# A change to a kernel

A Trainium2 kernel in raw Bass. Each change is traced through the code before it is run; then its result is given, and at the end why.

## The inputs

From the reference program:

~~~python
kernel_name = 'mk_gps_d1_gnn_r8_83e2a5'
~~~

The reference program's inputs, by name, type and shape:

~~~text
x: float32 [12500, 256]
src: int32 [200000]
dst: int32 [200000]
edge_weight: float32 [200000]
L0_gnn_weight: float32 [256, 256]
L0_mix_Wq: float32 [256, 256]
L0_mix_bq: float32 [256]
L0_mix_Wk: float32 [256, 256]
L0_mix_bk: float32 [256]
L0_mix_Wv: float32 [256, 256]
L0_mix_bv: float32 [256]
L0_mix_Wo: float32 [256, 256]
L0_mix_bo: float32 [256]
L0_mix_W1: float32 [256, 1024]
L0_mix_b1: float32 [1024]
L0_mix_W2: float32 [1024, 256]
L0_mix_b2: float32 [256]
L0_mix_ln1_g: float32 [256]
L0_mix_ln1_b: float32 [256]
L0_mix_ln2_g: float32 [256]
L0_mix_ln2_b: float32 [256]
L0_ffn_sW1: float32 [256, 256]
L0_ffn_sb1: float32 [256]
L0_ffn_sW2: float32 [256, 128]
L0_ffn_sb2: float32 [128]
L0_ffn_sW3: float32 [128, 256]
L0_ffn_sb3: float32 [256]
L0_ffn_eW1: float32 [4, 256, 128]
L0_ffn_eb1: float32 [4, 128]
L0_ffn_eW2: float32 [4, 128, 64]
L0_ffn_eb2: float32 [4, 64]
L0_ffn_eW3: float32 [4, 64, 256]
L0_ffn_eb3: float32 [4, 256]
L0_ffn_gW: float32 [256, 4]
L0_ffn_gb: float32 [4]
~~~

## The kernel

This version passes the check below. Parts that the changes do not touch are left out, as marked.

~~~python
from contextlib import ExitStack
import concourse.bass as bass
from concourse import mybir
ALU = mybir.AluOpType
ACT = mybir.ActivationFunctionType
AX = mybir.AxisListType
F32, BF16, I32 = mybir.dt.float32, mybir.dt.bfloat16, mybir.dt.int32
N, D, E = 12500, 256, 200000
T = 125
NT = N // T
P = 128
H2 = D // P
HEADS, DH = 8, 32
HPH = P // DH
FF = 1024
FC = FF // P
NE, EH2 = 4, 64
LN_EPS = 1e-5
KVW = P + HPH
COLS = E // T
RB, ST = 10, 4
SUPER = RB * ST
SUPERS = COLS // SUPER
BLOCKS = COLS // RB
CAP = 36
RW = 2
ROW = CAP * RW
MARK = 256.0
LOW = 7
CH = 17
AHEAD = 6
ENDS = (4, 8, 12, 17)
SPAN = 10
SLOTS = CH * P
REGION = SLOTS + 64
RECORDS = NT * REGION
ZEROS = REGION * RW // 4
TURN_A = 5
TURNS_A = NT // TURN_A
PER_TURN = 2 * ST
SPREAD = (2, 2, 2, 1, 1)
BODY = 4
TURNS = NT // BODY
A_FRONT, A_STEPS = 25, 25
B_STEPS, B_FRONT, B_BACK = 72, 10, 8
ROUTE_STEPS, ROUTE_FRONT, JOIN_STEPS, NORM_STEPS, DECODE_STEPS = 15, 5, 6, 12, 3
assert SUPERS == 2 * TURNS_A and RB == 2 * TURN_A and sum(SPREAD) == PER_TURN and COLS * T == E
assert RECORDS < 1 << 24 and NT * T == N
class Steps:
    def __init__(self, engine, sem, base=0):
        self.engine, self.sem, self.base, self.n = engine, sem, base, 0
    def issue(self, instruction):
        self.n += 1
        instruction.then_inc(self.sem, 1)
    def settle(self):
        self.engine.wait_ge(self.sem, self.base + self.n)
    def then(self, instruction):
        self.issue(instruction)
        self.settle()
def build(nc, x, src, dst, edge_weight, Wg, Wq, bq, Wk, bk, Wv, bv, Wo, bo, W1, b1, W2, b2, g1, be1, g2, be2,
          sW1, sb1, sW2, sb2, sW3, sb3, eW1, eb1, eW2, eb2, eW3, eb3, gW, gb, out):
    ctx = ExitStack()
    with ctx:
        def sb(name, shape, dt=F32):
            return ctx.enter_context(nc.sbuf_tensor(name, shape, dt))
        def sem(name):
            return ctx.enter_context(nc.semaphore(name))
        def sems(name, n):
            return [sem(f"{name}{i}") for i in range(n)]
        banks = [ctx.enter_context(nc.psum_tensor(f"bank{i}", [P, 512], F32)) for i in range(8)]
        support_d = nc.dram_tensor("support_rows", [N, D], F32, kind="Internal").ap()
        xn_d = nc.dram_tensor("xn_rows", [N, D], F32, kind="Internal").ap()
        q_d = nc.dram_tensor("q_phi", [NT, P, H2 * T], F32, kind="Internal").ap()
        table_d = nc.dram_tensor("edge_table", [RECORDS, RW], F32, kind="Internal").ap()
        wg = sb("wg", [P, H2, D])
        wq, wk, wv, wo = (sb(n, [P, H2, D]) for n in ("wq", "wk", "wv", "wo"))
        w1 = sb("w1", [P, H2, FF])
        w2 = sb("w2", [P, FC, D])
        sw1 = sb("sw1", [P, H2, D])
        sw2 = sb("sw2", [P, H2, P])
        sw3 = sb("sw3", [P, D])
        ew1 = sb("ew1", [P, H2, NE, P])
        ew2 = sb("ew2", [P, NE, EH2])
        ew3 = sb("ew3", [EH2 + 1, NE, D])
        gw = sb("gw", [P, H2, NE])
        bqc, b1c = sb("bqc", [P, H2]), sb("b1c", [P, FC])
        sb1c, sb2c = sb("sb1c", [P, H2]), sb("sb2c", [P, 1])
        eb1c, eb2c = sb("eb1c", [P, NE]), sb("eb2c", [EH2, NE])
        rows = {n: sb(n, [T, D]) for n in ("bkr", "bvr", "bor", "g1r", "be1r", "b2r", "g2r", "be2r", "sb3r")}
        gbr = sb("gbr", [T, NE])
        ident = sb("ident", [P, P])
        iota_n = sb("iota_n", [P, T])
        iota_s = sb("iota_s", [T, CAP])
        ones_b = sb("ones_b", [T, P], BF16)
        ones_c = sb("ones_c", [P, 1])
        before = sb("before", [T, T], BF16)
        upto = sb("upto", [T, T], BF16)
        iota_b = sb("iota_b", [T, NT], BF16)
        tiebreak = sb("tiebreak", [T, NE, NE])
        kvb = sb("kvb", [P, H2, KVW])
        late_i = sb("late", [T, 1], I32)
        zero_b = sb("zero_b", [T, P], BF16)
        eps = sb("eps", [T, 1])
        acc = sb("acc", [T, NT, D])
        WORK = 54 * 1024 // 4
        work = sb("work", [P, WORK])
        acc_flat = acc[:, :, :].rearrange("p a b -> p (a b)")
        w1_flat = w1[:, :, :].rearrange("p a b -> p (a b)")
        top = [0]
        def carve(shape, dt=F32, memory=work):
            words = 1
            for s in shape[1:]:
                words *= s
            words = words if dt != BF16 else -(-words // 2)
            a = memory[0:shape[0], top[0]:top[0] + words]
            top[0] += words
            assert top[0] <= memory.shape[1], top[0]
            if dt != F32:
                a = a.bitcast(dt)
            if len(shape) > 2:
                names = "abcd"[:len(shape) - 1]
                a = a.rearrange(f"p ({' '.join(names)}) -> p {' '.join(names)}",
                                **{k: s for k, s in zip(names, shape[1:])})
            return a
        src_i, dst_i = (carve([T, COLS], I32) for _ in range(2))
        wgt, grp, rel = (carve([T, COLS]) for _ in range(3))
        iota_i = carve([T, P], I32)
        top[0] = 0
        rec = carve([T, COLS, RW], F32, acc_flat)
        grp_b = carve([T, COLS], BF16, acc_flat)
        hot = [[carve([T, RB, ST, NT], BF16, acc_flat) for _ in range(2)] for _ in range(2)]
        slot = [[carve([T, RB, ST], F32, acc_flat) for _ in range(2)] for _ in range(2)]
        hot_f = [carve([T, RB, NT], F32, acc_flat) for _ in range(2)]
        place = carve([T, RB, CAP], F32, acc_flat)
        packed = [carve([T, RB, ROW + 1], F32, acc_flat) for _ in range(2)]
        stage = [carve([NT, ROW + 1], F32, acc_flat) for _ in range(4)]
        row_i = [carve([NT, 1], I32, acc_flat) for _ in range(PER_TURN)]
        xt, xn = ([carve([T, D], F32, acc_flat) for _ in range(TURN_A)] for _ in range(2))
        sup = [carve([T, D], F32, acc_flat) for _ in range(2)]
        stats6, mean_var = carve([T, TURN_A, 6], F32, acc_flat), carve([T, TURN_A, 2], F32, acc_flat)
        var4, rstd4, t4 = (carve([T, TURN_A], F32, acc_flat) for _ in range(3))
        kb, ke, kr, kphi = (carve([T, D], F32, acc_flat) for _ in range(4))
        vt = carve([T, H2, P + 1], F32, acc_flat)
        zeros = carve([NT, ZEROS], F32, acc_flat)
        region_i, full_i = (carve([NT, 1], I32, acc_flat) for _ in range(2))
        most = carve([NT, 4], F32, acc_flat)
        top[0] = 0
        qe, qr = (carve([P, H2 * T]) for _ in range(2))
        xnT = [carve([P, H2 * T]) for _ in range(2)]
        qphi = [carve([P, H2 * T]) for _ in range(2)]
        top[0] = 0
        ln, ln2 = carve([T, 16]), carve([T, 16])
        qT = [carve([P, H2 * T]) for _ in range(BODY)]
        xr = [carve([T, D]) for _ in range(BODY)]
        xo = [carve([T, D]) for _ in range(BODY)]
        zr = carve([T, H2, HPH])
        at = carve([T, D])
        atT, x1T = carve([P, H2 * T]), carve([P, H2 * T])
        r1 = carve([T, D])
        x1 = [carve([T, D]) for _ in range(2)]
        r2 = carve([T, D])
        hT = carve([P, FC, T])
        top[0] = 0
        rowbuf = [[carve([P, D]) for _ in range(CH)] for _ in range(2)]
        onehot = [carve([P, T]) for _ in range(CH)]
        recs = [carve([P, CH, RW]) for _ in range(2)]
        pair_i, rel_i = carve([P, CH], I32), carve([P, CH], I32)
        gidx = [carve([P, CH], I32) for _ in range(2)]
        rel_f = [carve([P, CH]) for _ in range(2)]
        xs = [carve([T, D]) for _ in range(2)]
        yn = carve([T, D])
        s2T = carve([P, T])
        lne = carve([T, 16])
        logit, soft, chosen, rank4 = (carve([T, NE]) for _ in range(4))
        beats, ties = carve([T, NE, NE]), carve([T, NE, NE])
        gstat = carve([T, 4])
        gwt = [carve([T, NE]) for _ in range(2)]
        top[0] = 0
        res = [carve([T, D], F32, w1_flat) for _ in range(2)]
        yT = carve([P, H2 * T], F32, w1_flat)
        s1T = carve([P, H2, T], F32, w1_flat)
        e1T = carve([P, NE, T], F32, w1_flat)
        top[0] = 0
        w2_flat = w2[:, :, :].rearrange("p a b -> p (a b)")
        e2T = carve([EH2 + 1, NE, T], F32, w2_flat)
        top[0] = 0
        all_src, all_dst = (carve([T, COLS], I32) for _ in range(2))
        all_w = carve([T, COLS])
        wide = carve([T, SPAN * T])
        wide_hot = carve([T, SPAN * T])
        edge_row = carve([T, D])
        edge_i, edge_w, edge_f, edge_s = carve([T, 1], I32), carve([T, 1]), carve([T, 1]), carve([T, NT // SPAN])
        span_o = carve([T, NT // SPAN])
        assert top[0] <= 2 * CH * D
        gate = sem("gate")
        loads, made, pool_step, edges_in = sem("loads"), sem("made"), sem("pool_step"), sem("edges_in")
        dve_step, cleared = sem("dve_step"), sem("cleared")
        hot_made, rank_ps, rank_read = sems("hot_made", 2), sems("rank_ps", 2), sems("rank_read", 2)
        place_made, packed_made, cast_made, placed, staged = (sem(n) for n in (
            "place_made", "packed_made", "cast_made", "placed", "staged"))
        row_made, scattered, pool_go = sem("row_made"), sem("scattered"), sem("pool_go")
        late_step, late_ps, late_ready, flag_step = (sem(n) for n in (
            "late_step", "late_ps", "late_ready", "flag_step"))
        x_in = sems("x_in", TURN_A)
        a_step, xn_made, xT_ps, xnT_made = (sem(n) for n in ("a_step", "xn_made", "xT_ps", "xnT_made"))
        sup_ps, kv_ps, q_ps, sup_read, kv_read = (sem(n) for n in (
            "sup_ps", "kv_ps", "q_ps", "sup_read", "kv_read"))
        kb_made, ke_made, qe_made, kphi_made, qphi_made, kv_added = (sem(n) for n in (
            "kb_made", "ke_made", "qe_made", "kphi_made", "qphi_made", "kv_added"))
        xn_stored = sems("xn_stored", TURN_A)
        sup_stored, q_stored = sems("sup_stored", 2), sems("q_stored", 2)
        mix_in = sems("mix_in", BODY)
        sums_open, kvb_made, mix_used, b_step = sem("sums_open"), sem("kvb_made"), sem("mix_used"), sem("b_step")
        at_ps, at_made, atT_ps, atT_made, wo_ps, r1_made, x1_made, x1T_ps, x1T_made, h_ps, h_made, ff_ps, ff_read = (
            sem(n) for n in ("at_ps", "at_made", "atT_ps", "atT_made", "wo_ps", "r1_made", "x1_made", "x1T_ps",
                             "x1T_made", "h_ps", "h_made", "ff_ps", "ff_read"))
        var1_made, std1_made, var2_made, std2_made = (sem(n) for n in ("var1_made", "std1_made", "var2_made", "std2_made"))
# ... lines 218 to 229 left out
        def moments(steps, dve, source, stats):
            steps.then(dve.bn_stats(stats[:, 0:6], source))
            dve.sem_inc(gate, 1)
            steps.then(dve.bn_aggr(stats[:, 6:8], stats[:, 0:6]))
# ... lines 234 to 246 left out
        MAGIC = 12582912.0
        with nc.Block() as block:
            @block.sync
            def _(sp):
                for a, d in ((src_i, src), (dst_i, dst), (wgt, edge_weight)):
                    sp.dma_start(a, d.rearrange("(p c) -> p c", p=T)).then_inc(edges_in, 16)
                for a, d in blocks + broadcasts:
                    sp.dma_start(a, d).then_inc(loads, 16)
                with nc.allow_non_contiguous_dma(reason="bias columns, once"):
                    for a, d in columns:
                        sp.dma_start(a, d).then_inc(loads, 16)
                for s, n in ((rank_read[0], 1), (rank_read[1], 1), (kphi_made, 1), (qphi_made, 1), (sup_read, 1),
                             (kv_read, 1), (kv_added, 1), (sup_stored[0], 16), (sup_stored[1], 16), (q_stored[0], 16),
                             (q_stored[1], 16), (mix_used, BODY), (ff_read, 1), (chunk_ps, 2 * CH), (agg_read, 2),
                             (l3_read, 1), (l2_made, 1), (gate_read, 1), (out_stored[0], 16), (out_stored[1], 16),
                             (yT_ps, 1), (place_made, 1), (row_made, 1), (late_step, 1), (wide_read, 1)):
                    sp.sem_inc(s, n)
                for j in range(TURN_A):
                    sp.sem_inc(xn_stored[j], 16)
                sp.wait_ge(loads, 16 * n_loads)
            @block.gpsimd
            def _(pool):
                pool.memset(zeros, 0.0).then_inc(made, 1)
                pool.iota(iota_i, pattern=[[1, P]], base=0, channel_multiplier=0).then_inc(made, 1)
                pool.iota(region_i, pattern=[[1, 1]], base=0, channel_multiplier=REGION).then_inc(made, 1)
                pool.iota(full_i, pattern=[[1, 1]], base=SLOTS + 1, channel_multiplier=REGION).then_inc(made, 1)
                pool.wait_ge(made, 4)
                table_rows = table_d.rearrange("(p c) w -> p (c w)", p=NT)
                for k in range(4):
                    pool.dma_start(table_rows[:, k * ZEROS:(k + 1) * ZEROS], zeros).then_inc(cleared if k else scattered, 16)
                pool.iota(iota_n[:, :], pattern=[[1, T]], base=0, channel_multiplier=0,
                          allow_small_or_imprecise_dtypes=True).then_inc(pool_step, 1)
                pool.iota(iota_s[:, :], pattern=[[1, CAP]], base=int(MARK), channel_multiplier=0,
                          allow_small_or_imprecise_dtypes=True).then_inc(pool_step, 1)
                pool.memset(kvb[:, :, :], 0.0).then_inc(pool_step, 1)
                pool.memset(ident[:, :], 0.0).then_inc(pool_step, 1)
                pool.memset(ones_b[:, :], 1.0).then_inc(pool_step, 1)
                pool.memset(ones_c[:, :], 1.0).then_inc(pool_step, 1)
                pool.memset(zero_b[:, :], 0.0).then_inc(pool_step, 1)
                pool.memset(tiebreak[:, :, :], 1.0).then_inc(pool_step, 1)
                for k in range(2):
                    pool.memset(packed[k], 1.0).then_inc(pool_step, 1)
                pool.memset(eps[:, :], LN_EPS).then_inc(pool_step, 1)
                pool.wait_ge(pool_step, 11)
                pool.affine_select(out=ident[:, :], in_=ident[:, :], compare_op=ALU.not_equal, fill=1.0, base=0,
                                   pattern=[[-1, P]], channel_multiplier=1).then_inc(pool_step, 1)
                pool.affine_select(out=before[:, :], in_=ones_b[:, 0:T], compare_op=ALU.is_gt, fill=0.0, base=0,
                                   pattern=[[1, T]], channel_multiplier=-1).then_inc(pool_step, 1)
                pool.affine_select(out=upto[:, :], in_=ones_b[:, 0:T], compare_op=ALU.is_ge, fill=0.0, base=0,
                                   pattern=[[-1, T]], channel_multiplier=1).then_inc(pool_step, 1)
                pool.affine_select(out=tiebreak[:, :, :], in_=tiebreak[:, :, :], compare_op=ALU.is_gt, fill=0.0,
                                   base=0, pattern=[[1, NE], [-1, NE]], channel_multiplier=0).then_inc(pool_step, 1)
                pool.wait_ge(pool_step, 15)
                pool.affine_select(out=before[:, :], in_=before[:, :], compare_op=ALU.not_equal, fill=MARK, base=0,
                                   pattern=[[-1, T]], channel_multiplier=1).then_inc(pool_step, 1)
                pool.affine_select(out=upto[:, :], in_=upto[:, :], compare_op=ALU.not_equal, fill=1.0 - MARK, base=0,
                                   pattern=[[-1, T]], channel_multiplier=1).then_inc(pool_step, 1)
                pool.wait_ge(pool_step, 17)
                pool.wait_ge(scattered, 16)
                pool.wait_ge(cleared, 48)
            @block.vector
            def _(dve):
                s = Steps(dve, dve_step)
                dve.wait_ge(made, 4)
                s.issue(dve.tensor_copy(iota_b[:, :], iota_i[:, 0:NT]))
                s.issue(dve.tensor_copy(row_i[0], region_i))
                s.issue(dve.memset(most, 0.0))
                dve.wait_ge(edges_in, 48)
                s.then(dve.tensor_scalar(grp, src_i, -float(T // 2), 1.0 / T, ALU.add, ALU.mult))
                s.then(dve.tensor_scalar(grp, grp, MAGIC, None, ALU.add))
                s.then(dve.tensor_scalar(grp, grp, -MAGIC, None, ALU.add))
                s.issue(dve.tensor_copy(grp_b, grp))
                s.then(dve.scalar_tensor_tensor(rel, grp, -float(T), src_i, ALU.mult, ALU.add))
                s.issue(dve.scalar_tensor_tensor(rec[:, :, 0], dst_i, float(1 << LOW), rel, ALU.mult, ALU.add))
                s.then(dve.tensor_copy(rec[:, :, 1], wgt))
# ... lines 322 to 334 left out
        with nc.Block() as block:
            @block.sync
            def _(sp):
                def turn(a, u, packs=True, last=False):
                    i = 2 * a + u
                    for j in range(TURN_A):
                        t = TURN_A * i + j
                        sp.wait_ge(xn_made, t + 1)
                        sp.dma_start(xn_d[bass.ds(t * T, T), :], xn[j]).then_inc(xn_stored[j], 16)
                        if not last:
                            sp.dma_start(xt[j], x[bass.ds((t + TURN_A) * T, T), :]).then_inc(x_in[j], 16)
                    for j in range(TURN_A):
                        t, v = TURN_A * i + j, (TURN_A * u + j) % 2
                        sp.wait_ge(sup_read, t + 2)
                        sp.dma_start(support_d[bass.ds(t * T, T), :], sup[v]).then_inc(sup_stored[v], 16)
                        sp.wait_ge(qphi_made, t + 2)
                        sp.dma_start(q_d[bass.ds(t, 1)].rearrange("t p c -> (t p) c"), qphi[v]).then_inc(q_stored[v], 16)
                for j in range(TURN_A):
                    sp.dma_start(xt[j], x[j * T:(j + 1) * T, :]).then_inc(x_in[j], 16)
                first_pass(sp, turn)
                for v in range(2):
                    sp.wait_ge(sup_stored[v], 16 * (NT // 2) + 16)
                    sp.wait_ge(q_stored[v], 16 * (NT // 2) + 16)
                for j in range(TURN_A):
                    sp.wait_ge(xn_stored[j], 16 * TURNS_A + 16)
            @block.gpsimd
            def _(pool):
                with pool.Fori(0, BLOCKS // PER_TURN) as i:
                    for q in range(PER_TURN):
                        m = PER_TURN * i + q
                        pool.wait_ge(scattered, 16 * m + 16)
                        pool.wait_ge(staged, m + 1)
                        pool.wait_ge(row_made, m + 1)
                        pool.sem_inc(pool_go, 1)
                        pool.indirect_dma_start(table_d, bass.IndirectOffsetOnAxis(row_i[q][:, 0:1], 0),
                                                stage[q % 4][:, 0:ROW], None).then_inc(scattered, 16)
                pool.wait_ge(scattered, 16 * BLOCKS + 16)
            @block.tensor
            def _(pe):
                def turn_x(t, j):
                    pe.wait_ge(xn_made, t + 1)
                    for f in range(H2):
                        mm = pe.transpose(banks[3][:, f * T:(f + 1) * T], xn[j][:, f * P:(f + 1) * P], ident[0:T, 0:T])
                    mm.then_inc(xT_ps, 1)
# ... lines 379 to 446 left out
            def _(act):
                def copy_x(t, v):
                    act.wait_ge(xT_ps, t + 1)
                    act.copy(xnT[v], banks[3][:, 0:H2 * T]).then_inc(xnT_made, 1)
                def cast(m, u, q):
                    if not (isinstance(m, int) and m < 2):
                        act.wait_ge(placed, m - 1)
                    act.copy(hot_f[q % 2], hot[u][q // ST][:, :, q % ST]).then_inc(cast_made, 1)
                def evict(m, q):
                    act.wait_ge(placed, m + 1)
                    if not (isinstance(m, int) and m < 4):
                        act.wait_ge(scattered, 16 * m - 32)
                        act.wait_ge(late_step, m - 2)
                        act.wait_ge(row_made, m - 2)
                    act.copy(stage[q % 4], rows_ps).then_inc(staged, 1)
                def turn(a, u, packs=True, last=False):
                    i, q = 2 * a + u, 0
                    for j in range(TURN_A):
                        t, v = TURN_A * i + j, (TURN_A * u + j) % 2
                        if packs:
                            if j == 0:
                                for h in range(2):
                                    act.wait_ge(hot_made[h], RB * i)
                            cast(PER_TURN * (i - 1) + q, 1 - u, q)
                        act.wait_ge(kb_made, t + 1)
                        act.wait_ge(kphi_made, t + 1)
                        act.activation(ke, kb, ACT.Exp)
                        act.activation(kr, kb, ACT.Relu).then_inc(ke_made, 1)
                        if packs:
                            evict(PER_TURN * (i - 1) + q, q)
                            q += 1
                        act.wait_ge(q_ps, t + 1)
                        act.wait_ge(qphi_made, t + 1)
                        for m in range(H2):
                            act.activation(qe[:, m * T:(m + 1) * T], banks[6][:, m * T:(m + 1) * T], ACT.Exp,
                                           bias=bqc[:, m:m + 1])
                        for m in range(H2):
                            mm = act.activation(qr[:, m * T:(m + 1) * T], banks[6][:, m * T:(m + 1) * T], ACT.Relu,
                                                bias=bqc[:, m:m + 1])
                        mm.then_inc(qe_made, 1)
                        if j < TURN_A - 1:
                            copy_x(t + 1, 1 - v)
                        second = packs and SPREAD[j] > 1
                        if second:
                            cast(PER_TURN * (i - 1) + q, 1 - u, q)
                        act.wait_ge(sup_stored[v], 16 * (TURN_A * a + (TURN_A * u + j) // 2) + 16)
                        act.wait_ge(sup_ps, t + 1)
                        act.copy(sup[v], banks[4][0:T, 0:D]).then_inc(sup_read, 1)
                        if second:
                            evict(PER_TURN * (i - 1) + q, q)
                            q += 1
                        if not last and j == TURN_A - 1:
                            copy_x(t + 1, 1 - v)
                copy_x(0, 0)
                first_pass(act, turn)
                for h in range(2):
                    act.wait_ge(hot_made[h], RB * TURNS_A)
                for q in range(PER_TURN):
                    cast(PER_TURN * (TURNS_A - 1) + q, 1, q)
                    evict(PER_TURN * (TURNS_A - 1) + q, q)
            @block.vector
            def _(dve):
# ... lines 509 to 533 left out
                def rank(i, u, r, h):
                    dve.wait_ge(rank_ps[h], RB * i + r + 1)
                    dve.tensor_reduce(slot[u][h][:, r], ranks[h].rearrange("p (k b) -> p k b", k=ST), AX.X,
                                      ALU.max).then_inc(rank_read[h], 1)
# ... lines 538 to 546 left out
                def place_block(m, u, q):
# ... lines 548 to 556 left out
                    if not (isinstance(m, int) and m < 2):
                        dve.wait_ge(placed, m - 1)
                    dve.tensor_tensor(packed[q % 2][:, :, 0:ROW].rearrange("p r (s w) -> p r s w", w=RW),
                                      place.unsqueeze(3).to_broadcast([T, RB, CAP, RW]),
                                      records[:, bass.ds(m, 1)].rearrange("p b r w -> p (b r) w").unsqueeze(2)
                                      .to_broadcast([T, RB, CAP, RW]), ALU.mult).then_inc(packed_made, 1)
                def turn(p, u, packs=True, last=False):
                    i, q = 2 * p + u, 0
# ... lines 565 to 636 left out
            def _(sp):
                def load(i, j):
                    t = BODY * i + j
                    sp.wait_ge(mix_used, t + 1)
                    sp.dma_start(qT[j], q_d[bass.ds(t, 1)].rearrange("t p c -> (t p) c")).then_inc(mix_in[j], 16)
                    sp.dma_start(xr[j], xn_d[bass.ds(t * T, T), :]).then_inc(mix_in[j], 16)
                    sp.dma_start(xo[j], x[bass.ds(t * T, T), :]).then_inc(mix_in[j], 16)
                with sp.Fori(0, TURNS) as i:
                    for j in range(BODY):
                        load(i, j)
# ... lines 647 to 712 left out
            def _(act):
                def copies(t):
                    act.wait_ge(atT_ps, t + 1)
                    act.copy(atT, banks[2][:, 0:H2 * T]).then_inc(atT_made, 1)
                def hidden(t, c):
                    act.wait_ge(h_ps, 2 * t + c + 1)
                    for m in range(c * FC // 2, (c + 1) * FC // 2):
                        mm = act.activation(hT[:, m, :], banks[5 + c][:, m % 4 * T:(m % 4 + 1) * T], ACT.Relu,
                                            bias=b1c[:, m:m + 1])
                    if c:
                        mm.then_inc(h_made, 1)
                def x1_copy(t):
                    act.wait_ge(x1T_ps, t + 1)
                    act.copy(x1T, banks[4][:, 0:H2 * T]).then_inc(x1T_made, 1)
                def turn(i, first=False, last=False):
                    for j in range(BODY):
                        t = BODY * i + j
                        front = not (last and j == BODY - 1)
                        if front:
                            copies(t + 1)
                        hidden(t, 0)
                        if not (first and j == 0):
                            deviation(t - 1, var2_made, std2_made, ln2)
                        hidden(t, 1)
                        if front:
                            deviation(t + 1, var1_made, std1_made, ln)
                            x1_copy(t + 1)
                def deviation(t, variance, made, stats):
                    act.wait_ge(variance, t + 1)
                    act.activation(stats[:, 9:10], stats[:, 7:8], ACT.Sqrt, bias=eps[:, 0:1]).then_inc(made, 1)
                copies(0)
                deviation(0, var1_made, std1_made, ln)
                x1_copy(0)
                turn(0, first=True)
                with act.Fori(1, TURNS - 1) as i:
                    turn(i)
                turn(TURNS - 1, last=True)
                deviation(NT - 1, var2_made, std2_made, ln2)
# ... lines 751 to 785 left out
                def second_norm(b, t, j):
                    dve.wait_ge(std2_made, t + 1)
                    b.then(dve.reciprocal(ln2[:, 8:9], ln2[:, 9:10]))
                    b.then(dve.tensor_scalar(r2, r2, ln2[:, 6:7], ln2[:, 8:9], ALU.subtract, ALU.mult))
                    b.then(dve.tensor_tensor(r2, r2, rows["g2r"][:, :], ALU.mult))
                    b.then(dve.tensor_tensor(acc_flat[:, bass.ds(t * D, D)], r2, xo[j], ALU.add))
                    dve.sem_inc(mix_used, 1)
                def turn(i, first=False, last=False):
                    b = Steps(dve, b_step, B_FRONT + B_STEPS * i - (0 if first else B_BACK))
                    for j in range(BODY):
                        t = BODY * i + j
                        front = not (last and j == BODY - 1)
                        back = not (first and j == 0)
                        n = (i, j + 1) if j < BODY - 1 else (i + 1, 0)
                        if front:
                            normalise(b, *n)
                        if back:
                            second_moments(b, t - 1, (j - 1) % BODY)
                        if front:
                            b.issue(dve.tensor_tensor(xr[n[1]], xr[n[1]], rows["bor"][:, :], ALU.add))
                        if back:
                            second_norm(b, t - 1, (j - 1) % BODY)
                        if front:
                            first_norm(b, *n)
                    assert last or b.n == B_STEPS - B_BACK * first, b.n
                    return b
                b = Steps(dve, b_step)
                normalise(b, 0, 0)
                b.then(dve.tensor_tensor(xr[0], xr[0], rows["bor"][:, :], ALU.add))
                first_norm(b, 0, 0)
                assert b.n == B_FRONT, b.n
                turn(0, first=True)
                with dve.Fori(1, TURNS - 1) as i:
                    turn(i)
                b = turn(TURNS - 1, last=True)
                second_moments(b, NT - 1, (NT - 1) % BODY)
                second_norm(b, NT - 1, (NT - 1) % BODY)
        y_ps = banks[2][:, H2 * T:2 * H2 * T]
        s1_ps, s2_ps = banks[2][:, 0:H2 * T], banks[2][:, 0:T]
        logits_ps = banks[4][0:T, 0:NE]
        shared_ps = banks[5][0:T, 0:D]
        expert_ps = [banks[7 - e // 2][0:T, e % 2 * D:(e % 2 + 1) * D] for e in range(NE)]
        def turn_y(pe, n):
            pe.wait_ge(yn_made, n + 1)
            pe.wait_ge(l2_made, n + 1)
            for f in range(H2):
                mm = pe.transpose(y_ps[:, f * T:(f + 1) * T], yn[:, f * P:(f + 1) * P], ident[0:T, 0:T])
            mm.then_inc(yT_ps, 1)
        def first_shared(pe, n):
            pe.wait_ge(yT_made, n + 1)
            for m in range(H2):
                for f in range(H2):
                    mm = pe.matmul(s1_ps[:, m * T:(m + 1) * T], sw1[:, f, m * P:(m + 1) * P],
                                   yT[:, f * T:(f + 1) * T], start=f == 0, stop=f == H2 - 1)
            mm.then_inc(l1_ps, 1)
            pe.wait_ge(gate_read, n + 1)
            for f in range(H2):
                mm = pe.matmul(logits_ps, yT[:, f * T:(f + 1) * T], gw[:, f, :], start=f == 0, stop=f == H2 - 1)
            mm.then_inc(logits_made, 1)
        def first_experts(pe, n, experts):
            for e in experts:
                for f in range(H2):
                    mm = pe.matmul(banks[3][:, e * T:(e + 1) * T], ew1[:, f, e, :], yT[:, f * T:(f + 1) * T],
                                   start=f == 0, stop=f == H2 - 1)
            if e == NE - 1:
                mm.then_inc(l1_ps, 1)
        def second_layers(pe, n):
            pe.wait_ge(l1_made, n + 1)
            for m in range(H2):
                pe.matmul(s2_ps, sw2[:, m, :], s1T[:, m, :], start=m == 0, stop=m == H2 - 1)
            for e in range(NE):
                mm = pe.matmul(banks[3][0:EH2, e * T:(e + 1) * T], ew2[:, e, :], e1T[:, e, :], start=True, stop=True)
            mm.then_inc(l2_ps, 1)
        def third_layers(pe, n):
            pe.wait_ge(l2_made, n + 2)
            pe.wait_ge(l3_read, n + 1)
            pe.matmul(shared_ps, s2T, sw3[:, :], start=True, stop=True)
            for e in range(NE):
                mm = pe.matmul(expert_ps[e], e2T[:, e, :], ew3[:, e, :], start=True, stop=True)
            mm.then_inc(l3_ps, 1)
        def hidden_layers(act, n):
            act.wait_ge(yT_ps, n + 2)
            act.copy(yT, y_ps).then_inc(yT_made, 1)
            act.wait_ge(l1_ps, 2 * n + 1)
            for m in range(H2):
                act.activation(s1T[:, m, :], s1_ps[:, m * T:(m + 1) * T], ACT.Relu, bias=sb1c[:, m:m + 1])
            act.wait_ge(gexp_go, 2 * n + 1)
            act.activation(soft, soft, ACT.Exp).then_inc(gexp_made, 1)
            act.wait_ge(l1_ps, 2 * n + 2)
            for e in range(NE):
                mm = act.activation(e1T[:, e, :], banks[3][:, e * T:(e + 1) * T], ACT.Relu, bias=eb1c[:, e:e + 1])
            mm.then_inc(l1_made, 1)
            act.wait_ge(l2_ps, n + 1)
            act.wait_ge(l3_ps, n + 1)
            act.activation(s2T, s2_ps, ACT.Relu, bias=sb2c[:, 0:1])
            for e in range(NE):
                mm = act.activation(e2T[0:EH2, e, :], banks[3][0:EH2, e * T:(e + 1) * T], ACT.Relu, bias=eb2c[:, e:e + 1])
            mm.then_inc(l2_made, 1)
            act.wait_ge(gexp_go, 2 * n + 2)
            act.activation(soft, soft, ACT.Exp).then_inc(gexp_made, 1)
        def row_stats(s, dve, n, h):
            dve.wait_ge(agg_read, n + 3)
            s.issue(dve.bn_stats(lne[:, 0:6], xs[h]))
        def row_variance(s, dve):
            s.settle()
            dve.sem_inc(gate, 1)
            s.then(dve.bn_aggr(lne[:, 6:8], lne[:, 0:6]))
            s.then(dve.tensor_scalar(lne[:, 9:10], lne[:, 7:8], LN_EPS, None, ALU.add))
        def root_seed(s, dve):
            s.then(dve.tensor_scalar(lne[:, 10:11].bitcast(I32), lne[:, 9:10].bitcast(I32), 1, None, ALU.logical_shift_right))
            s.then(dve.tensor_scalar(lne[:, 11:12].bitcast(I32), lne[:, 10:11].bitcast(I32), -1.0, float(0x5F3759DF),
                                     ALU.mult, ALU.add))
        def root_step(s, dve, three):
            s.then(dve.scalar_tensor_tensor(lne[:, 10:11], lne[:, 11:12], lne[:, 11:12], lne[:, 9:10], ALU.mult, ALU.mult))
            s.then(dve.scalar_tensor_tensor(lne[:, 11:12], lne[:, 10:11], -three, lne[:, 11:12], ALU.add, ALU.mult))
        def normal_rows(s, dve, n, h):
            s.then(dve.tensor_scalar(lne[:, 8:9], lne[:, 11:12], -1.0 / 8192.0, None, ALU.mult))
            dve.wait_ge(yT_ps, n + 1)
            dve.tensor_scalar(yn, xs[h], lne[:, 6:7], lne[:, 8:9], ALU.subtract, ALU.mult).then_inc(yn_made, 1)
        def norm(s, dve, n, h):
            row_stats(s, dve, n, h)
            row_variance(s, dve)
            root_seed(s, dve)
            for three in (3.0, 12.0, 768.0):
                root_step(s, dve, three)
            normal_rows(s, dve, n, h)
        def largest(e, dve):
            e.issue(dve.tensor_reduce(gstat[:, 0:1], logit, AX.X, ALU.max))
        def ask_exp(e, dve):
            e.settle()
            dve.tensor_scalar(soft, logit, gstat[:, 0:1], None, ALU.subtract).then_inc(gexp_go, 1)
        def total_exp(e, dve, count):
            dve.wait_ge(gexp_made, count)
            e.settle()
            e.then(dve.tensor_reduce(gstat[:, 1:2], soft, AX.X, ALU.add))
            e.issue(dve.reciprocal(gstat[:, 2:3], gstat[:, 1:2]))
        def route_logits(e, dve, n):
            dve.wait_ge(logits_made, n + 1)
            e.settle()
            dve.tensor_tensor(logit, logits_ps, gbr[:, :], ALU.add).then_inc(gate_read, 1)
            dve.wait_ge(gate_read, n + 2)
            largest(e, dve)
            ask_exp(e, dve)
        def route_gates(e, dve, n):
            total_exp(e, dve, 2 * n + 1)
            e.settle()
            e.then(dve.tensor_scalar(logit, soft, gstat[:, 2:3], None, ALU.mult))
            largest(e, dve)
        mine = logit.unsqueeze(2).to_broadcast([T, NE, NE])
        others = logit.unsqueeze(1).to_broadcast([T, NE, NE])
        def route_compare(e, dve):
            e.issue(dve.tensor_tensor(beats, others, mine, ALU.is_gt))
            e.then(dve.tensor_tensor(ties, others, mine, ALU.is_equal))
            e.then(dve.tensor_tensor(ties, ties, tiebreak[:, :, :], ALU.mult))
        def route_count(e, dve):
            e.then(dve.tensor_tensor(beats, beats, ties, ALU.add))
            e.then(dve.tensor_reduce(rank4, beats, AX.X, ALU.add))
            e.then(dve.tensor_scalar(chosen, rank4, 1.5, None, ALU.is_lt))
        def route_weights(e, dve, n, h):
            dve.wait_ge(gexp_made, 2 * n + 2)
            e.then(dve.tensor_tensor(soft, soft, chosen, ALU.mult))
            total_exp(e, dve, 2 * n + 2)
            e.settle()
            e.issue(dve.tensor_scalar(gwt[h], soft, gstat[:, 2:3], None, ALU.mult))
        def combine_shared(c, e, dve, n, h, use):
            dve.wait_ge(l3_ps, n + 2)
            dve.wait_ge(out_stored[h], use)
            c.then(dve.tensor_tensor(res[h], shared_ps, xs[h], ALU.add))
            c.issue(dve.tensor_tensor(res[h], res[h], rows["sb3r"][:, :], ALU.add))
            e.settle()
        def combine_expert(c, dve, h, k):
            c.settle()
            c.issue(dve.scalar_tensor_tensor(res[h], expert_ps[k], gwt[h][:, k:k + 1], res[h], ALU.mult, ALU.add))
            if k == NE - 1:
                c.settle()
                dve.sem_inc(l3_read, 1)
                dve.sem_inc(res_made, 1)
        def route_steps(dve, n, second):
            e = Steps(dve, route_step, ROUTE_STEPS * n)
            e.n = ROUTE_FRONT if second else 0
            return e
        def store_result(sp, t, h, count):
            sp.wait_ge(res_made, count)
            sp.dma_start(out[bass.ds(t * T, T), :], res[h]).then_inc(out_stored[h], 16)
        agg = [banks[h][0:T, 0:D] for h in range(2)]
        with nc.Block() as block:
            @block.sync
            def _(sp):
                regions = table_d.rearrange("(t n) w -> t n w", n=REGION)
                def load(g, h):
                    sp.dma_start(recs[h].rearrange("p c w -> p (c w)"),
                                 regions[bass.ds(g, 1), 0:SLOTS, :].rearrange("t (p c) w -> (t p) (c w)", c=CH)
                                 ).then_inc(recs_in[h], 16)
                def group(g, h, loads=True, results=True):
                    if loads:
                        sp.wait_ge(recs_used, g + 1)
                        load(g + 2, h)
                    if results:
                        store_result(sp, g - 2, h, g - 1)
                load(0, 0)
                load(1, 1)
                for g in range(2):
                    group(g, g, results=False)
                with sp.Fori(1, NT // 2 - 1) as i:
                    for h in range(2):
                        group(2 * i + h, h)
                for g in range(NT - 2, NT + 2):
                    group(g, g % 2, loads=False)
                for h in range(2):
                    sp.wait_ge(recs_in[h], 16 * (NT // 2))
                    sp.wait_ge(out_stored[h], 16 * (NT // 2) + 16)
            @block.gpsimd
            def _(pool):
                with pool.Fori(0, NT // 2) as i:
                    for h in range(2):
                        g = 2 * i + h
                        for q in range(4):
                            if q == 0:
                                pool.wait_ge(gidx_made, g + 1)
                            pool.wait_ge(chunk_ps, CH * g + ENDS[q])
                            pool.sem_inc(pool_go, 1)
                            for c in range(ENDS[q - 1] if q else 0, ENDS[q]):
                                pool.indirect_dma_start(rowbuf[h][c], None, support_d,
                                                        bass.IndirectOffsetOnAxis(gidx[h][:, c:c + 1], 0)
                                                        ).then_inc(landed[4 * h + q], 16)
            @block.tensor
            def _(pe):
                def sum_chunks(g, i, h, chunks):
                    for c in chunks:
                        q = sum(c >= end for end in ENDS)
                        if c == 0 or c in ENDS:
                            size = ENDS[q] - (ENDS[q - 1] if q else 0)
                            pe.wait_ge(landed[4 * h + q], 16 * size * i + 16 * size)
                        if c == 0:
                            pe.wait_ge(agg_read, g + 1)
                        pe.wait_ge(onehot_made, CH * g + c + 1)
                        pe.matmul(agg[h], onehot[c], rowbuf[h][c], start=c == 0, stop=c == CH - 1).then_inc(chunk_ps, 1)
                def group(i, h, gathers=True, norms=True, joins=True):
                    g = 2 * i + h
                    n = g - 1
                    if gathers:
                        sum_chunks(g, i, h, range(0, 2))
                    if joins:
                        third_layers(pe, n - 1)
                    if gathers:
                        sum_chunks(g, i, h, range(2, 5))
                    if norms:
                        turn_y(pe, n)
                    if gathers:
                        sum_chunks(g, i, h, range(5, 8))
                    if norms:
                        first_shared(pe, n)
                    if gathers:
                        sum_chunks(g, i, h, range(8, 10))
                    if norms:
                        first_experts(pe, n, (0, 1))
                    if gathers:
                        sum_chunks(g, i, h, range(10, 12))
                    if norms:
                        first_experts(pe, n, (2, 3))
                    if gathers:
                        sum_chunks(g, i, h, range(12, 15))
                    if norms:
                        second_layers(pe, n)
                    if gathers:
                        sum_chunks(g, i, h, range(15, 17))
                group(0, 0, norms=False, joins=False)
                group(0, 1, joins=False)
                with pe.Fori(1, NT // 2) as i:
                    for h in range(2):
                        group(i, h)
                group(NT // 2, 0, gathers=False)
                group(NT // 2, 1, gathers=False, norms=False)
            @block.scalar
            def _(act):
                with act.Fori(0, NT) as n:
                    hidden_layers(act, n)
            @block.vector
            def _(dve):
                def decode(g, i, h):
                    d = Steps(dve, decode_step, DECODE_STEPS * g)
                    dve.wait_ge(recs_in[h], 16 * i + 16)
                    d.then(dve.tensor_scalar(pair_i, recs[h][:, :, 0], float((N << LOW) - 1), None, ALU.min))
                    d.issue(dve.tensor_scalar(rel_i, pair_i, (1 << LOW) - 1, None, ALU.bitwise_and))
                    dve.tensor_scalar(gidx[h], pair_i, LOW, None, ALU.logical_shift_right).then_inc(gidx_made, 1)
                    d.settle()
                    d.issue(dve.tensor_copy(rel_f[h], rel_i))
                def select(g, h, c):
                    if c == 0:
                        dve.wait_ge(decode_step, DECODE_STEPS * g + DECODE_STEPS)
                    dve.wait_ge(chunk_ps, CH * g + CH + c + 1)
                    dve.tensor_scalar(onehot[c], iota_n[:, :], rel_f[h][:, c:c + 1], recs[h][:, c, 1:2], ALU.is_equal,
                                      ALU.mult).then_inc(onehot_made, 1)
                def add_edges(g, h):
                    dve.wait_ge(chunk_ps, CH * g + 3 * CH)
                    dve.tensor_tensor(xs[h], agg[h], acc_flat[:, bass.ds(g * D, D)], ALU.add).then_inc(agg_read, 1)
                def group(i, h, gathers=True, norms=True, joins=True, more=True):
                    g = 2 * i + h
                    n, m = g - 1, g - 2
                    s = Steps(dve, norm_step, NORM_STEPS * n)
                    e1, e2 = route_steps(dve, n, False), route_steps(dve, m, True)
                    j = Steps(dve, join_step, JOIN_STEPS * m)
                    for c in range(CH):
                        if c == 0:
                            if norms:
                                add_edges(n, 1 - h)
                            if more:
                                decode(g + 1, i + h, 1 - h)
                        if norms:
                            if c == 1:
                                row_stats(s, dve, n, 1 - h)
                            if c == 2:
                                row_variance(s, dve)
                            if c == 3:
                                root_seed(s, dve)
                                root_step(s, dve, 3.0)
                            if c == 4:
                                root_step(s, dve, 12.0)
                                root_step(s, dve, 768.0)
                            if c == 5:
                                normal_rows(s, dve, n, 1 - h)
                        if joins:
                            if c == 2:
                                ask_exp(e2, dve)
                            if c == 6:
                                route_compare(e2, dve)
                            if c == 7:
                                route_count(e2, dve)
                            if c == 8:
                                route_weights(e2, dve, m, h)
                            if c == 9:
                                combine_shared(j, e2, dve, m, h, 16 * (i - 1) + 16)
                            if 10 <= c < 10 + NE:
                                combine_expert(j, dve, h, c - 10)
                        if norms:
                            if c == 14:
                                route_logits(e1, dve, n)
                            if c == 16:
                                route_gates(e1, dve, n)
                        if gathers:
                            if c == CH - 3:
                                dve.wait_ge(onehot_made, CH * g + CH)
                                dve.sem_inc(recs_used, 1)
                            if c < CH - AHEAD:
                                select(g, h, c + AHEAD)
                            elif more:
                                select(g + 1, 1 - h, c + AHEAD - CH)
                    assert not norms or (s.n == NORM_STEPS and e1.n == ROUTE_FRONT), (s.n, e1.n)
                    assert not joins or (e2.n == ROUTE_STEPS and j.n == JOIN_STEPS), (e2.n, j.n)
                dve.memset(e2T[EH2:EH2 + 1, :, :], 1.0).then_inc(l3_ps, 1)
                decode(0, 0, 0)
                for c in range(AHEAD):
                    select(0, 0, c)
                group(0, 0, norms=False, joins=False)
                group(0, 1, joins=False)
                with dve.Fori(1, NT // 2 - 1) as i:
                    for h in range(2):
                        group(i, h)
                group(NT // 2 - 1, 0)
                group(NT // 2 - 1, 1, more=False)
                group(NT // 2, 0, gathers=False, more=False)
                group(NT // 2, 1, gathers=False, norms=False, more=False)
        with nc.Block() as block:
            @block.sync
            def _(sp):
                with sp.If(sp.value_load(late_i[0:1, 0:1], min_val=0, max_val=1) > 0):
                    for a, d in ((all_src, src), (all_dst, dst), (all_w, edge_weight)):
                        sp.dma_start(a, d.rearrange("(p c) -> p c", p=T)).then_inc(all_in, 16)
                    with sp.Fori(0, NT // 2) as i:
                        for h in range(2):
                            store_result(sp, 2 * i + h, h, NT + 2 * i + h + 1)
                    for h in range(2):
                        sp.wait_ge(out_stored[h], 16 * NT + 16)
            @block.gpsimd
            def _(pool):
                with pool.If(pool.value_load(late_i[0:1, 0:1], min_val=0, max_val=1) > 0):
                    pool.iota(wide, pattern=[[1, SPAN * T]], base=0, channel_multiplier=0,
                              allow_small_or_imprecise_dtypes=True).then_inc(wide_made, 1)
                    pool.iota(span_o, pattern=[[SPAN * T, NT // SPAN]], base=0, channel_multiplier=0,
                              allow_small_or_imprecise_dtypes=True).then_inc(wide_made, 1)
                    with pool.Fori(0, COLS) as c:
                        pool.wait_ge(edge_made, c + 1)
                        pool.sem_inc(pool_go, 1)
                        pool.indirect_dma_start(edge_row, None, support_d, bass.IndirectOffsetOnAxis(edge_i[:, 0:1], 0)
                                                ).then_inc(edge_in, 16)
            @block.tensor
            def _(pe):
                with pe.If(pe.value_load(late_i[0:1, 0:1], min_val=0, max_val=1) > 0):
                    with pe.Fori(0, COLS) as c:
                        pe.wait_ge(edge_in, 16 * c + 16)
                        for k in range(NT // SPAN):
                            pe.wait_ge(wide_hot_made, NT // SPAN * c + k + 1)
                            pe.wait_ge(wide_read, NT // SPAN * c + k + 1)
                            for b in range(SPAN):
                                mm = pe.matmul(banks[b // 2][0:T, b % 2 * D:(b % 2 + 1) * D],
                                               wide_hot[:, b * T:(b + 1) * T], edge_row, start=True, stop=True)
                            mm.then_inc(wide_ps, 1)
                    with pe.Fori(NT, 2 * NT) as n:
                        turn_y(pe, n)
                        first_shared(pe, n)
                        first_experts(pe, n, range(NE))
                        second_layers(pe, n)
                        third_layers(pe, n)
            @block.scalar
            def _(act):
                with act.If(act.value_load(late_i[0:1, 0:1], min_val=0, max_val=1) > 0):
                    with act.Fori(NT, 2 * NT) as n:
                        hidden_layers(act, n)
            @block.vector
            def _(dve):
                with dve.If(dve.value_load(late_i[0:1, 0:1], min_val=0, max_val=1) > 0):
                    dve.wait_ge(all_in, 48)
                    dve.wait_ge(wide_made, 2)
                    with dve.Fori(0, COLS) as c:
                        w = Steps(dve, wide_step, 4 * c)
                        dve.sem_inc(gate, 1)
                        w.issue(dve.tensor_copy(edge_w, all_w[:, bass.ds(c, 1)]))
                        w.issue(dve.tensor_copy(edge_f, all_src[:, bass.ds(c, 1)]))
                        w.issue(dve.tensor_copy(edge_i, all_dst[:, bass.ds(c, 1)]))
                        w.settle()
                        dve.sem_inc(edge_made, 1)
                        w.then(dve.tensor_scalar(edge_s, span_o, edge_f[:, 0:1], -1.0, ALU.subtract, ALU.mult))
                        for k in range(NT // SPAN):
                            n = NT // SPAN * c + k
                            dve.tensor_scalar(wide_hot, wide, edge_s[:, k:k + 1], edge_w[:, 0:1], ALU.is_equal,
                                              ALU.mult).then_inc(wide_hot_made, 1)
                            dve.wait_ge(wide_ps, n + 1)
                            for b in range(SPAN // 2):
                                sums = acc_flat[:, (SPAN * k + 2 * b) * D:(SPAN * k + 2 * b + 2) * D]
                                mm = dve.tensor_tensor(sums, banks[b][0:T, :], sums, ALU.add)
                            mm.then_inc(wide_read, 1)
                    dve.wait_ge(wide_read, COLS * (NT // SPAN) + 1)
                    with dve.Fori(0, NT // 2) as i:
                        for h in range(2):
                            t = 2 * i + h
                            n = NT + t
                            dve.tensor_copy(xs[h], acc_flat[:, bass.ds(t * D, D)]).then_inc(agg_read, 1)
                            norm(Steps(dve, norm_step, NORM_STEPS * n), dve, n, h)
                            e1, e2 = route_steps(dve, n, False), route_steps(dve, n, True)
                            route_logits(e1, dve, n)
                            route_gates(e1, dve, n)
                            ask_exp(e2, dve)
                            route_compare(e2, dve)
                            route_count(e2, dve)
                            route_weights(e2, dve, n, h)
                            j = Steps(dve, join_step, JOIN_STEPS * n)
                            combine_shared(j, e2, dve, n, h, 16 * (NT // 2) + 16 * i + 16)
                            for k in range(NE):
                                combine_expert(j, dve, h, k)
_INS = ["x", "src", "dst", "edge_weight", "L0_gnn_weight", "L0_mix_Wq", "L0_mix_bq", "L0_mix_Wk", "L0_mix_bk",
        "L0_mix_Wv", "L0_mix_bv", "L0_mix_Wo", "L0_mix_bo", "L0_mix_W1", "L0_mix_b1", "L0_mix_W2", "L0_mix_b2",
# ... lines 1237 to 1239 left out
_OUTS = [((N, D), "float32")]
def kernel(**inputs):
# ... lines 1242 to 1247 left out
    for name in _INS:
        a = _np.ascontiguousarray(inputs[name])
        arrays[f"in_{name}_dram"] = a
        args.append(nc.dram_tensor(f"in_{name}_dram", a.shape, _mybir.dt.from_np(a.dtype), kind="ExternalInput").ap())
    for i, (shape, dtype) in enumerate(_OUTS):
        dt = _mybir.dt.from_np(_np.dtype(dtype))
        args.append(nc.dram_tensor(f"out_{i}_dram", shape, dt, kind="ExternalOutput").ap())
# ... lines 1255 to 1258 left out
~~~

## The check

Each version is built for the chip and then run in the instruction-level simulator with its race detector on. The run must end, and the outputs must be finite and agree with the reference within bounds. A version can fail by a data race, a semaphore race, a deadlock, NaN or inf, wrong values, a read of memory that it has not written, or a refusal by the build. The simulator fills memory that was never written with NaN and refuses most reads of bytes that still belong to an earlier tile.

## Change 1, to the kernel above

~~~diff
--- before.py
+++ after.py
@@ -971,7 +971,8 @@
         with nc.Block() as block:
             @block.sync
             def _(sp):
-                regions = table_d.rearrange("(t n) w -> t n w", n=REGION)
+                other_d = nc.dram_tensor("other_t", [RECORDS, RW], F32, kind="Internal").ap()
+                regions = other_d.rearrange("(t n) w -> t n w", n=REGION)
                 def load(g, h):
                     sp.dma_start(recs[h].rearrange("p c w -> p (c w)"),
                                  regions[bass.ds(g, 1), 0:SLOTS, :].rearrange("t (p c) w -> (t p) (c w)", c=CH)
~~~

### Trace

1. The diff has one hunk, in the third block's sync program. It adds `other_d = nc.dram_tensor("other_t", [RECORDS, RW], F32, kind="Internal").ap()`, a DRAM tensor of the shape of `table_d`, and builds `regions` from `other_d` instead of `table_d`. The consumer is `load(g, h)`, which fills `recs[h]` and raises `recs_in[h]` by 16. No semaphore, PSUM bank or SBUF shape changes.

2. Sizes. REGION = 17 * 128 + 64 = 2240 and NT = 12500 / 125 = 100, so RECORDS = 224000. At RW = 2 and four bytes, the new tensor takes 1792000 bytes of DRAM. HBM is 24 GiB per core pair, so space is no concern. The name "other_t" differs from "support_rows", "xn_rows", "q_phi" and "edge_table". The declaration sits inside a block function, while the others sit in `build` before any block. Does that refuse the build? `nc.dram_tensor` is a call on the same `nc`, and no printed line restricts where it is called. The access is unchanged: `regions[bass.ds(g, 1), 0:SLOTS, :]` covers 2176 records of 8 bytes, and the last g is 99, ending at 99 * 2240 + 2176 = 223936, below 224000. Bounds hold.

3. Who writes `other_t`? The table's writers are in gpsimd. The first block has `table_rows = table_d.rearrange("(p c) w -> p (c w)", p=NT)` and four DMAs of `zeros`. ZEROS = 2240 * 2 / 4 = 1120 words, so four of them clear each region of 4480 words. The second block has `pool.indirect_dma_start(table_d, bass.IndirectOffsetOnAxis(row_i[q][:, 0:1], 0), stage[q % 4][:, 0:ROW], None)`. Both name `table_d`. `other_d` is a local of the third block's sync function, so neither an earlier block nor another engine's function in the printed text can reach it. Omitted lines lie before that function or in other scopes and cannot use this local.

4. First trip. Before the loop, `load(0, 0)` reads records 0 to 2175 of `other_t` into `recs[0]`, with no wait before it. All 17408 bytes were never written. `load(1, 1)` does the same from record 2240. A middle trip, i = 25 and h = 0, loads g + 2 = 52 from record 116480, equally unwritten. The last load comes at i = 48, h = 1: g = 97, loading 99. Every load is of unwritten bytes.

5. Does Internal DRAM start as zeros? The passing kernel clears `table_d` itself, and the check states that the simulator fills memory never written with NaN. So `recs` receives NaN, unless the DMA's read is itself refused.

6. What would a consumer do with it? `decode(0, 0, 0)` waits `recs_in[0]` at 16, then runs `tensor_scalar(pair_i, recs[h][:, :, 0], float((N << LOW) - 1), None, ALU.min)`. N << 7 is 1600000, so the bound is 1599999. The min of a NaN and its conversion to int32 are not defined by the code. The shift by 7 then gives `gidx`, and an out-of-range value could make the gather from `support_d` leave its 12500 rows. Separately `select` multiplies by `recs[h][:, c, 1:2]`, the NaN weight: 0 * NaN is NaN, so `onehot` would be NaN, as would `agg[0]` after the matmul.

7. Is there a race or a hang ahead of that? The load is now the only access to `other_t`, and reads alone of this DRAM tensor cannot race. `recs_in`, `recs_used` and `gidx_made` keep their counts: each load still raises 16, and group g + 2 still waits `recs_used` at g + 1. `decode(1, ...)` is called with `i + h` = 0 and waits `recs_in[1]` at 16, met by `load(1, 1)`. The writers of `table_d` still drain through `cleared` at 48 and `scattered` at 16 * BLOCKS + 16, where BLOCKS = 1600 / 10 = 160. Nothing waits on the contents, so control flow closes without a hang. `late_i` is set from earlier work, not from `recs`.

8. Weighing. The fault occurs on every schedule: the first DMA of the third block reads DRAM that no instruction wrote. The forecast is a refusal or report at that read of never-written memory, ahead of anything downstream. NaN in the output is the alternative where the DMA merely carries the fill onward, since `onehot` and `agg` would take it in; an out-of-range gather index would again be an access fault. Finite wrong values are unlikely with a NaN weight, and a build refusal has no printed line behind it.

Verdict before the run: it reads memory that it has not written, or goes out of bounds (chance of passing: 2 in 100).

### Result

The version produced NaN or inf.

~~~text
NonfiniteError: other_t has 4352 nan elements, 100%
~~~

## Trying a fix

Steps 3 to 5 found this: nothing writes `other_t`, and the message's 4352 elements at 100% are the 2176 records of 2 words in `load(0, 0)`. A repair must copy the finished `table_d` into `other_d` before both first loads.

~~~diff
--- before.py
+++ after.py
@@ -195,5 +195,5 @@
         gate = sem("gate")
         loads, made, pool_step, edges_in = sem("loads"), sem("made"), sem("pool_step"), sem("edges_in")
-        dve_step, cleared = sem("dve_step"), sem("cleared")
+        dve_step, cleared, table_copied = sem("dve_step"), sem("cleared"), sem("table_copied")
         hot_made, rank_ps, rank_read = sems("hot_made", 2), sems("rank_ps", 2), sems("rank_read", 2)
         place_made, packed_made, cast_made, placed, staged = (sem(n) for n in (
@@ -984,4 +984,7 @@
                     if results:
                         store_result(sp, g - 2, h, g - 1)
+                sp.dma_start(other_d.rearrange("(p c) w -> p (c w)", p=NT),
+                             table_d.rearrange("(p c) w -> p (c w)", p=NT)).then_inc(table_copied, 16)
+                sp.wait_ge(table_copied, 16)
                 load(0, 0)
                 load(1, 1)
~~~

The copy moves 100 rows of 4480 words, all 224000 records, from a table that gpsimd cleared and whose scatters it drained earlier. The wait at 16 puts every load from `other_t` after the landed copy. New risks are one more semaphore, whose total partly rests on left-out lines, and a DRAM-to-DRAM DMA of 17920-byte rows. Both look well within limits, and all other counts stay as they were. Chance of passing: 92 in 100.

The patched version passed the check.

The run confirms that the copy and its wait cure the fault under the check; the patched version was not run on a chip. The separate source stays, and the patch gives up starting `load(0, 0)` before a copy of the whole table. "A repair must copy" is too strong: clearing and scattering `other_d` too would also supply records. The message does not single out `load(0, 0)`, since `load(1, 1)` reads as many elements.

## Why change 1 failed

The rule is the check's own: memory never written holds NaN, so a reader of an Internal DRAM tensor such as `other_t` needs a writer of that same tensor before its first read. Before the change `regions` was built on `table_d`, which gpsimd clears and scatters into, waiting for `cleared` and for `scattered` up to 16 * BLOCKS + 16 before the gathering block.

A chip would be harmed too (not run): by the code, the edge records never reach `other_t`, so the gather's indices and weights would come from whatever those bytes held.

The trace in hindsight. The mechanism forecast was right: a stop at the read of never-written DRAM. Step 3 decided it by showing that no instruction can write `other_d`, and step 4 sized the first reads. The stop was reported as NaN in `other_t`, before any effect that step 6 lists.

Step 7's "group g + 2 still waits `recs_used` at g + 1" holds when read as the load of group g + 2, since `group(g, h)` waits for g + 1 and then loads g + 2. Steps 1, 3 and 8 call the gathering block the third; the program whose sync function loads `qT`, `xr` and `xo` likely has a block of its own before it, though that program's header is among the lines left out. The argument does not rest on the number.

The results settle step 2's doubt, since a declaration inside the block function builds and the patched version keeps it there, and step 5's, since Internal DRAM starts as NaN here. Step 6's conversion of NaN and its out-of-range gather were not reached.

To carry over. When a change points a reader at a newly declared DRAM tensor, check that some instruction writes that tensor under that name before the first read; matching shape, bounds and semaphore counts do not show it.
